# A change to a kernel

A Trainium2 kernel in raw Bass. Each change is traced through the code before it is run; then its result is given, and at the end why.

## The inputs

The reference program's inputs, by name, type and shape:

~~~text
L0_attn_x: float32 [4, 512, 256]
L0_attn_w_qa: float32 [256, 192]
L0_attn_q_norm_w: float32 [192]
L0_attn_w_qb: float32 [192, 3072]
L0_attn_w_kva: float32 [256, 128]
L0_attn_kv_norm_w: float32 [64]
L0_attn_w_kvb: float32 [64, 4096]
L0_attn_w_o: float32 [2048, 256]
L0_ffn_gate_w: float32 [64, 256]
L0_ffn_experts_w1: float32 [64, 176, 256]
L0_ffn_experts_w2: float32 [64, 256, 176]
L0_ffn_shared_gate_up: float32 [704, 256]
L0_ffn_shared_down: float32 [256, 352]
L1_attn_in_proj_w: float32 [1160, 256]
L1_attn_conv_w: float32 [512, 1, 4]
L1_attn_conv_b: float32 [512]
L1_attn_out_proj_w: float32 [256, 512]
L1_attn_A_log: float32 [8]
L1_attn_D_skip: float32 [512]
L1_attn_dt_bias: float32 [8]
L1_ffn_gate_w: float32 [704, 256]
L1_ffn_up_w: float32 [704, 256]
L1_ffn_down_w: float32 [256, 704]
L1_ffn_gate_s: float32 [704]
L1_ffn_up_s: float32 [704]
L1_ffn_down_s: float32 [256]
~~~

## The kernel

This version passes the check below. Parts that the changes do not touch are left out, as marked.

~~~python
import math
from contextlib import ExitStack
import numpy as np
import concourse.bass as bass
from concourse import mybir
F32 = mybir.dt.float32
BF16 = mybir.dt.bfloat16
ALU = mybir.AluOpType
ACT = mybir.ActivationFunctionType
AX = mybir.AxisListType
P = 128
BATCH, SEQ, DIM = 4, 512, 256
TOKENS = BATCH * SEQ
TILES = TOKENS // P
TB = SEQ // P
KC = DIM // P
HEADS, DN, DR, DV = 16, 128, 64, 128
QL, KVL = 192, 64
QL2 = QL - P
QE = KVL + DR
HG = 4
GROUPS = HEADS // HG
EXPERTS, EI, TOPK = 64, 176, 6
EA, EB = P, EI - P
ROWS = 2 * P
MAX_TILES = TOKENS * TOPK // ROWS + EXPERTS
LOOP_TILES = 8
PAIRS = LOOP_TILES // 2
ROW_SLOTS = 4
SPAN = TOKENS // 2
UPPER = EXPERTS * SPAN
FAR = 2 * UPPER + SPAN
# ... lines 33 to 38 left out
INTER = 704
FF_CHUNKS = [(128 * i, min(128, INTER - 128 * i)) for i in range((INTER + 127) // 128)]
ATT_SCALE = 1.0 / math.sqrt(DN + DR)
RMS_EPS, LN_EPS = 1e-6, 1e-5
START = 4
LOW = -3e38
N_MARKS = TOKENS // ROWS + MAX_TILES // LOOP_TILES
def build(nc, a, out):
    ctx = ExitStack()
    with ctx:
        def sb(name, shape, dt=F32):
            return ctx.enter_context(nc.sbuf_tensor(name, shape, dt))
        def sem(name):
            return ctx.enter_context(nc.semaphore(name))
        x = sb("x", [P, TILES, DIM])
        xnT = sb("xnT", [P, KC, TOKENS])
        tables = sb("tables", [P, 4 * P + TB * DR * 2 + 2 * SEQ + N_MARKS + EXPERTS])
        ident = tables[:, 0:P]
# ... lines 57 to 69 left out
        above = tables[:, o + N_MARKS:o + N_MARKS + EXPERTS]
# ... lines 71 to 73 left out
        stats = sb("stats", [P, TILES, 6])
        mv = sb("mv", [P, TILES, 2])
        rstd = sb("rstd", [P, TILES])
        rvar = sb("rvar", [P, TILES])
        w_a = sb("w_a", [P, KC, 3 * P])
        qn1 = sb("qn1", [P, 1])
        qn2 = sb("qn2", [QL2, 1])
        kvn = sb("kvn", [KVL, 1])
# ... lines 82 to 91 left out
        late = sb("late", [P, 2 * KC * INTER + len(FF_CHUNKS) * DIM])
# ... lines 93 to 95 left out
        r1 = sb("r1", [P, 9472])
        r2 = sb("r2", [P, 14336])
        w2buf = sb("w2buf", [P, 8 * DIM])
        weight = sb("weight", [P, TILES, TOPK])
        scratch = sb("scratch", [P, 1172])
# ... lines 101 to 107 stand in the diff
        returned = sent
        def carve(arena, at, shape, parts=P):
            n = int(np.prod(shape))
            ap = arena[0:parts, at:at + n]
            if len(shape) == 2:
                ap = ap.rearrange("p (a b) -> p a b", a=shape[0])
            if len(shape) == 3:
                ap = ap.rearrange("p (a b c) -> p a b c", a=shape[0], b=shape[1])
            return ap, at + n
        wqbT, e = carve(r1, 0, (HEADS, QL))
        wkvT, e = carve(r1, e, (2, HEADS, KVL))
        w_o, e = carve(r1, e, (HEADS, DIM))
# ... lines 120 to 126 stand in the diff
        OT, e = carve(r1, 0, (HEADS // 2, SEQ))
        QT0, e = carve(r1, e, (HG, SEQ))
# ... lines 129 to 132 left out
        prob3, _ = carve(w2buf, 0, (4, HG, P))
        wqe1, e = carve(r2, 0, (HEADS, QE))
        wqe2, e = carve(r2, e, (HEADS, QE))
        cq1, e = carve(r2, e, (SEQ,))
        cq2, e = carve(r2, e, (SEQ,))
# ... lines 138 to 140 left out
        sq, e = carve(r2, e, (3, SEQ))
# ... lines 142 to 150 left out
        taken, _ = carve(scratch, 0, (TB, EXPERTS))
        taken_pad, e = carve(scratch, e, (TB, EXPERTS + 2))
        comb, _ = carve(r2, 14080, (TB, EXPERTS))
        mask, e = carve(scratch, e, (TB, EXPERTS))
        top8, e = carve(scratch, e, (TB, 8))
        near8, e = carve(scratch, e, (TB, 8))
        rsum, e = carve(scratch, e, (TB,))
        before, e = carve(scratch, e, (TB + 1, EXPERTS))
# ... lines 159 to 165 left out
        n_tiles, e = carve(r2, e, (EXPERTS,))
        tile_end, e = carve(r2, e, (EXPERTS,))
        ended, e = carve(r2, e, (EXPERTS,))
        spread, e = carve(r2, e, (EXPERTS,))
        tile_exp, e = carve(r2, e, (1,))
        tile_got, e = carve(r2, e, (1,))
# ... lines 172 to 182 stand in the diff
        zs, e = carve(r2, e, (CH, SEQ))
        bcd, e = carve(r2, e, (TB, BCD))
# ... lines 185 to 201 left out
        fsl0, _ = carve(w2buf, TOPK * DIM, (SEQ,))
        fsl1 = w_a[:].rearrange("p k n -> p (k n)")[:, 0:SEQ]
        fsl = (fsl0, fsl1)
        negmax = sb("negmax", [P, 16])
# ... lines 206 to 221 stand in the diff
            eng.dma_start(dst, src).then_inc(loads[key], 16)
            n_load[key] = n_load.get(key, 0) + 16
# ... lines 224 to 240 stand in the diff
                load(sp, "ffn0", sdT[0:n, c, :], a["sdT"][lo:lo + n, :])
            load(sp, "mamba", w_in[:], a["w_in"].rearrange("(k p) n -> p k n", p=P))
# ... lines 243 to 248 left out
        def issue_late_loads(sp):
# ... lines 250 to 255 left out
            for dst, src in ((gate_s, "gate_s"), (up_s, "up_s")):
                load(sp, "ffn1", dst[:], a[src])
# ... lines 258 to 302 stand in the diff
                self.var = rvar[:, at:at + TB]
                self.rstd = rstd[:, at:at + TB]
        def norm_stats(dve, N, b, i):
            nc.vector.bn_stats(N.stats[:, i, :], x[:, b * TB + i, :]).then_inc(N.done["stat"], 1)
        def norm_variance(dve, N, b):
            done = NORM_STEPS * b + TB
            for i in range(TB):
                dve.wait_ge(N.done["stat"], done - TB + i + 1)
                nc.vector.bn_aggr(N.mv[:, i, :], N.stats[:, i, :]).then_inc(N.done["stat"], 1)
            dve.wait_ge(N.done["stat"], done + TB)
            nc.vector.tensor_scalar(N.var, N.mv[:, :, 1], LN_EPS, None, ALU.add).then_inc(N.done["stat"], 1)
            dve.wait_ge(N.done["stat"], done + TB + 1)
            nc.vector.reciprocal(N.var, N.var).then_inc(N.done["stat"], 1)
        def norm_root(act, N, b):
            act.wait_ge(N.done["stat"], NORM_STEPS * (b + 1))
            nc.scalar.activation(N.rstd, N.var, ACT.Sqrt).then_inc(N.done["root"], 1)
        def norm_apply(dve, N, b, to):
            dve.wait_ge(N.done["root"], b + 1)
            for i in range(TB):
                nc.vector.tensor_scalar(to[:, i, :], x[:, b * TB + i, :], N.mv[:, i, 0:1], N.rstd[:, i:i + 1],
                                        ALU.subtract, ALU.mult).then_inc(N.done["xn"], 1)
        def norm_tensor(pe, N, b, of, k, at=None):
            at = N.banks[k] if at is None else at
            pe.wait_ge(N.done["xn"], TB * (b + 1))
# ... lines 327 to 368 stand in the diff
        LAG = 3
        SCORE, TRANS, VALUE, QUERY = (0, 1, 2, 3), (4, 5), 6, 7
# ... lines 371 to 374 left out
        def need(eng, s, value):
            if value > 0:
                eng.wait_ge(s, value)
        def row_tokens(b):
            return slice(b * SEQ, (b + 1) * SEQ) if isinstance(b, int) else bass.ds(b * SEQ, SEQ)
# ... lines 380 to 384 left out
        def prob_at(i):
            return (prob01[:, 0], prob01[:, 1:3], prob2, prob3)[i]
# ... lines 387 to 392 stand in the diff
                                                xnT[:, k, row_tokens(b)], start=(k == 0), stop=(k == KC - 1))
                    last.then_inc(A["proj"], 1)
            def mean_squares(b, n):
                if n == 0:
                    pe.wait_ge(A["sq"], 3 * b + 3)
                    nc.tensor.matmul(bank[3][:], ones[:], sq[:, 0, :], start=True, stop=False)
                    nc.tensor.matmul(bank[3][:], ones[0:QL2, :], sq[0:QL2, 1, :], start=False, stop=True)\
                        .then_inc(A["ms"], 1)
                else:
                    pe.wait_ge(A["inv"], 4 * b + 1)
# ... lines 403 to 417 left out
            def q_transpose(i, at):
                for h in range(HG):
                    last = nc.tensor.transpose(bank[at][:, h * P:(h + 1) * P],
                                               qs[:, i, h * QE:(h + 1) * QE], ident)
                last.then_inc(A["qt"], 1)
# ... lines 423 to 434 stand in the diff
                    if i % 2:
                        pe.wait_ge(A["rope_v"], 2 * b + i // 2 + 1)
# ... lines 437 to 479 left out
            def slot(g, at, with_next):
                first, final = g % GROUPS == 0, at >= NU
# ... lines 482 to 524 left out
            def output(b, i):
# ... lines 526 to 528 left out
                    pe.wait_ge(A["res"], TB * b + i - 1)
                for c in range(HEADS // 2):
# ... lines 531 to 541 stand in the diff
                    for at in range(NU):
                        slot(b * GROUPS + hg, at, hg + 1 < GROUPS)
# ... lines 544 to 561 left out
        def att_scalar(act):
# ... lines 563 to 567 left out
            def root(b, n):
# ... lines 569 to 571 left out
                else:
                    nc.scalar.activation(rk[0:KVL, :], rk[0:KVL, :], ACT.Sqrt).then_inc(A["root"], 1)
            def row_values(b):
                act.wait_ge(A["vt"], b + 1)
                nc.scalar.copy(V.rearrange("p i c -> p (i c)"), bank[3][:, 0:TB * KVL]).then_inc(A["v"], 1)
            def q_copy(g, i, at):
                act.wait_ge(A["q"], TB * g + i + 1)
                nc.scalar.copy(qs[:, i, :], bank[at][:]).then_inc(A["qs"], 1)
            def qt_copy(g, i, at):
                act.wait_ge(A["qt"], TB * g + i + 1)
                nc.scalar.copy(QT[g % 2][:, :, i * P:(i + 1) * P],
                               bank[at][:].rearrange("p (h c) -> p h c", h=HG)).then_inc(A["qte"], 1)
# ... lines 584 to 589 stand in the diff
                i = u // HG
# ... lines 591 to 606 left out
            def slot(g, at, with_next):
# ... lines 608 to 617 left out
                if g >= GROUPS and g % GROUPS == 0:
                    if at == 4:
                        norm_evacuate(act, nc.scalar.copy, N1, g // GROUPS - 1, 0)
                    if at == 7:
# ... lines 622 to 630 stand in the diff
                more = b + 1 < BATCH
# ... lines 632 to 644 left out
        def att_vector(dve, route):
# ... lines 646 to 654 left out
            def inverse(b, n):
                r = rq if n == 0 else rk[0:KVL, :]
                dve.wait_ge(A["ms"], 2 * b + n + 1)
                nc.vector.tensor_scalar(r, bank[3][:] if n == 0 else bank[3][0:KVL, :], RMS_EPS, None, ALU.add)\
                    .then_inc(A["inv"], 1)
                dve.wait_ge(A["inv"], 4 * b + 2 * n + 1)
                nc.vector.reciprocal(r, r).then_inc(A["inv"], 1)
# ... lines 662 to 685 left out
            def route_slot(c, hg, at):
# ... lines 687 to 704 left out
                if hg == 1 and at == 12:
                    route.downward(c)
                if hg == 1 and at == 13:
# ... lines 708 to 713 stand in the diff
                    route.portions(c)
# ... lines 715 to 721 left out
            def inverse_sum(g, u):
                dve.wait_ge(A["exp"], NU * g + u + 1)
                nc.vector.reciprocal(rrow[:, u:u + 1], rowsum[:, u:u + 1]).then_inc(A["rr"], 1)
# ... lines 725 to 740 left out
            def slot(g, at):
                first = g % GROUPS == 0
# ... lines 743 to 757 left out
            def row(b):
                for hg in range(GROUPS):
                    g = b * GROUPS + hg
                    for at in range(NU):
# ... lines 762 to 764 left out
                        if b:
# ... lines 766 to 773 stand in the diff
            first_ropes(0)
            for b in range(BATCH):
# ... lines 776 to 798 left out
        def rope(api, eng, i, parts_done, n_parts, done, tmp):
# ... lines 800 to 806 left out
            api.tensor_tensor(ta, q[:, :, KVL:QE], c, ALU.mult).then_inc(parts_done, 1)
            api.tensor_tensor(tb[:, :, 0:half], q[:, :, KVL + half:QE], s1, ALU.mult).then_inc(parts_done, 1)
            api.tensor_tensor(tb[:, :, half:DR], q[:, :, KVL:KVL + half], s2, ALU.mult).then_inc(parts_done, 1)
# ... lines 810 to 817 stand in the diff
                pool.wait_ge(A["qs"], TB * g + i + 1)
                need(pool, A["rope_p"], n)
# ... lines 820 to 836 left out
                        send(b - 1, 2 * TB + u)
# ... lines 838 to 844 stand in the diff
        MCREDIT = ("tr", "trc", "up", "hid", "down", "ey")
# ... lines 846 to 851 stand in the diff
                t = TB * c + i
# ... lines 853 to 855 left out
            last.then_inc(R["lg"], 1)
        def route_counts(pe, c, at):
            pe.wait_ge(R["mask"], c + 1)
            chosen = mask.rearrange("p t e -> p (t e)")
            nc.tensor.matmul(bank[at][:, 0:TB * EXPERTS], le, chosen, start=True, stop=True)
            nc.tensor.matmul(bank[at][:, TB * EXPERTS:], ones[:], chosen, start=True, stop=True)\
                .then_inc(R["count"], 1)
# ... lines 863 to 865 left out
        class Route:
            def __init__(self, dve):
                self.dve = dve
                self.steps = 0
            def step(self, ins):
                self.steps += 1
                ins.then_inc(R["step"], 1)
                self.dve.wait_ge(R["step"], self.steps)
# ... lines 874 to 906 left out
            def ranks(self, c, at):
                nc.vector.tensor_tensor(key, before[:, 0:TB, :], bank[at][:, 0:TB * EXPERTS]
                                        .rearrange("p (t e) -> p t e", t=TB), ALU.add).then_inc(R["ranked"], 1)
                self.dve.wait_ge(R["ranked"], c + 1)
# ... lines 911 to 917 left out
            def nearest(self, c):
# ... lines 919 to 924 stand in the diff
            def shares(self, c):
                self.dve.wait_ge(R["exp"], c + 1)
# ... lines 927 to 939 left out
            def tiles_needed(self):
                step, V_ = self.step, nc.vector
# ... lines 942 to 947 left out
            def tile_places(self):
                step, V_ = self.step, nc.vector
# ... lines 950 to 954 left out
                step(V_.tensor_scalar(tile_at, tile_at, 1.0 * ROWS, None, ALU.mult))
                step(V_.tensor_scalar(tile_up, tile_at, 1.0 * SPAN, 1.0 * UPPER, ALU.is_ge, ALU.mult))
# ... lines 957 to 962 stand in the diff
                step, V_ = self.step, nc.vector
                marks = MAX_TILES // LOOP_TILES
                step(V_.tensor_tensor(ended[0:1, 0:marks], tile_end[0:1, EXPERTS - 1:EXPERTS]
                                      .to_broadcast([1, marks]), loop_marks[0:1, :], ALU.is_gt))
                step(V_.tensor_reduce(tile_exp0, ended[0:1, 0:marks], axis=AX.X, op=ALU.add))
# ... lines 968 to 980 stand in the diff
            pool.wait_ge(zeroed[h], 16 * ZERO_PARTS + 16)
        def send(c, n):
            t, k = TB * c + n // TOPK, n % TOPK
# ... lines 984 to 989 stand in the diff
                nc.gpsimd.indirect_dma_start(
# ... lines 991 to 997 stand in the diff
                nc.vector.scalar_tensor_tensor(out=x[:, t, :], in0=gath[t % 2][:, k, :],
                                               scalar=weight[:, t, k:k + 1], in1=x[:, t, :],
                                               op0=ALU.mult, op1=ALU.add).then_inc(M["used"], 1)
        LT8 = LOOP_TILES
        HALF = P // 2
        def steps_of(eng):
            eng.wait_ge(R["trips"], 1)
            return eng.value_load(trips[0:1, 0:1], min_val=EXPERTS // LT8, max_val=MAX_TILES // LT8)
        def last_step(eng):
            eng.wait_ge(R["trips"], 1)
            return eng.value_load(trips[0:1, 1:2], min_val=EXPERTS // LT8 - 1, max_val=MAX_TILES // LT8 - 1)
        def experts_sp(sp):
            steps = steps_of(sp)
            def rows(it, j):
                at = sp.value_load(tile_row[0:1, bass.ds(P + it * LT8 + j, 1)], min_val=0,
                                   max_val=FAR + SPAN - ROWS)
# ... lines 1014 to 1033 left out
        def experts_tensor(pe):
# ... lines 1035 to 1045 left out
            def tokens(q, t, k):
                c = (KC * t + k) * ROWS
                return eT[:, q % 2, c:c + ROWS]
            def up(it, q):
# ... lines 1050 to 1065 left out
            def down(it, q):
# ... lines 1067 to 1082 left out
            def step(it, with_next):
                for q in range(PAIRS):
                    if q + 1 < PAIRS:
                        turn(it, 2 * q + 2)
                        turn(it, 2 * q + 3)
                    elif with_next:
                        turn(it + 1, 0)
                        turn(it + 1, 1)
                    up(it, q)
                    if q:
                        down(it, q - 1)
                down(it, PAIRS - 1)
# ... lines 1095 to 1099 left out
        def experts_scalar(act):
            steps = steps_of(act)
            with act.Fori(0, steps) as it:
# ... lines 1103 to 1109 left out
                def store(q, t):
                    j = 2 * q + t
                    at = act.value_load(tile_row[0:1, bass.ds(P + it * LT8 + j, 1)], min_val=0,
                                        max_val=FAR + SPAN - ROWS)
                    act.wait_ge(M["ey"], LT8 * it + j + 1 + START)
                    act.dma_start(returned[bass.ds(at, ROWS), :].rearrange("(p o) c -> p (o c)", p=P),
                                  ey[:, 2 * (q % 2) + t, :]).then_inc(stored[q % 2], 16)
                for q in range(PAIRS):
                    hidden(q)
                    if q:
                        store(q - 1, 0)
# ... lines 1121 to 1129 stand in the diff
            def turned(it, j):
                q, t = j // 2, j % 2
                dve.wait_ge(M["tr"], LT8 * it + j + 1 + START)
                hold(dve, "dve", M["up"], LT8 * it + 2 * q - 2 + START)
                nc.vector.tensor_copy(eT[:, q % 2, t * KC * ROWS:(t + 1) * KC * ROWS], bank[t][:])\
# ... lines 1135 to 1141 stand in the diff
                for q in range(PAIRS):
                    if q + 1 < PAIRS:
                        turned(it, 2 * q + 2)
                        turned(it, 2 * q + 3)
                    elif with_next:
                        turned(it + 1, 0)
                        turned(it + 1, 1)
                    if q:
                        result(it, q - 1)
                result(it, PAIRS - 1)
# ... lines 1152 to 1187 left out
        def shared_silu(act, b, chunks):
            for c in chunks:
                lo, w = SH_CHUNKS[c]
                n = 3 * b + c
                act.wait_ge(M["sgate"], n + 1)
                need(act, M["shid"], n - 1)
                nc.scalar.activation(sgl[0:w, n % 2, :], bank[SGATE[n % 2]][0:w, :], ACT.Silu).then_inc(M["ssil"], 1)
        def shared_hidden(dve, b, chunks):
            need(dve, M["sdown"], TB * (b - 1))
            for c in chunks:
                lo, w = SH_CHUNKS[c]
                n = 3 * b + c
                dve.wait_ge(M["sup"], n + 1)
                dve.wait_ge(M["ssil"], n + 1)
                nc.vector.tensor_tensor(shid[0:w, b % 2, c, :], bank[SUP[n % 2]][0:w, :], sgl[0:w, n % 2, :], ALU.mult)\
                    .then_inc(M["shid"], 1)
        def shared_add(dve, b):
            for i in range(TB):
                t = TB * b + i
                dve.wait_ge(M["sdown"], t + 1)
                nc.vector.tensor_tensor(x[:, t, :], bank[SDOWN[b][i % 2]][:, 0:DIM], x[:, t, :], ALU.add)\
                    .then_inc(M["sacc"], 1)
# ... lines 1210 to 1308 left out
        def ssm_tensor(pe):
# ... lines 1310 to 1421 left out
            for b in range(BATCH):
# ... lines 1423 to 1426 left out
                def down(i):
# ... lines 1428 to 1760 left out
        def _(sp):
# ... lines 1762 to 1778 left out
            for g in range(BATCH):
                sp.wait_ge(F["res"], TB * (g + 1))
                sp.dma_start(out[g * SEQ:(g + 1) * SEQ, :].rearrange("(t p) c -> p t c", p=P),
                             x[:, TB * g:TB * (g + 1), :]).then_inc(loads["out"], 16)
            sp.wait_ge(loads["out"], 16 * BATCH)
        @block.gpsimd
        def _(pool):
            for s in [M[k] for k in MCREDIT]:
                pool.sem_inc(s, START)
            for s in stored:
# ... lines 1789 to 1823 stand in the diff
            shared_silu(act, 0, (0, 1))
# ... lines 1825 to 1828 left out
            route_exp(act, c)
# ... lines 1830 to 1856 stand in the diff
            c = BATCH - 1
            shared_hidden(dve, 0, (0, 1, 2))
# ... lines 1859 to 1877 left out
            shared_add(dve, 2)
# ... lines 1879 to 1915 stand in the diff
            norm_tensor(pe, N1, c, xn1, 0, 6)
# ... lines 1917 to 1922 stand in the diff
            shared_up(pe, 1, (1, 2))
# ... lines 1924 to 1928 left out
            shared_down(pe, 2)
# ... lines 1930 to 1946 stand in the diff
    future = np.where(r[None, :] > r[:, None], -1e30, 0.0)
# ... lines 1948 to 1951 left out
    inv = f(1.0) / np.power(f(10000.0), pos2 / f(DR)).astype(f)
    wavelen = f(2.0 * np.pi) / inv
    ramp = np.clip((f(1024) / wavelen - f(1.0)) / f(3.0), f(0), f(1)).astype(f)
    inv = (inv * (f(1.0) - ramp) + inv / f(16.0) * ramp).astype(f)
# ... lines 1956 to 1966 left out
def lay_out(i):
# ... lines 1968 to 1971 left out
    kr = w_kva[:, KVL:]
    w_a = np.concatenate([w_qa, kr[:, DR // 2:], kr[:, :DR // 2], w_kva], axis=1)
# ... lines 1974 to 2015 left out
~~~

## The check

Each version is built for the chip and then run in the instruction-level simulator with its race detector on. The run must end, and the outputs must be finite and agree with the reference within bounds. A version can fail by a data race, a semaphore race, a deadlock, NaN or inf, wrong values, a read of memory that it has not written, or a refusal by the build. The simulator fills memory that was never written with NaN and refuses most reads of bytes that still belong to an earlier tile.

## Change 1, to the kernel above

~~~diff
--- before.py
+++ after.py
@@ -101,7 +101,8 @@
         gath1 = sb("gath1", [P, TOPK, DIM])
         zeros = gath1[:].rearrange("p k c -> p (k c)")[:, 0:4 * DIM]
         slots = sb("slots", [P, TILES, TOPK], mybir.dt.uint32)
-        tile_row = sb("tile_row", [1, 2 * P], mybir.dt.int32)
+        tile_row = sb("tile_row", [1, 2 * P + 8], mybir.dt.int32)
+        least = sb("least", [P, 8])
         trips = sb("trips", [1, 2], mybir.dt.int32)
         assert LOOP_TILES * ROWS <= 2 * SPAN
         sent = nc.dram_tensor("sent", (FAR + SPAN, DIM), F32).ap()
@@ -120,7 +121,7 @@
         wvo, e = carve(spent, 0, (HEADS // 2, DIM))
         sguT, e = carve(spent, e, (KC, 2 * SHI))
         sdT, e = carve(spent, e, (3, DIM))
-        xn, _ = carve(r1, 0, (TILES, DIM))
+        xn, _ = carve(late, 0, (TILES, DIM))
         fgT, e = carve(late, 0, (KC, INTER))
         fuT, e = carve(late, e, (KC, INTER))
         fdT, e = carve(late, e, (len(FF_CHUNKS), DIM))
@@ -172,11 +173,14 @@
         tile_at, e = carve(r2, e, (1,))
         tile_up, e = carve(r2, e, (1,))
         tile_exp0, e = carve(r2, e, (1,), 1)
+        nearest_row, e = carve(r2, e, (1,), 8)
+        tile_need, e = carve(r2, e, (1,), 8)
         eraw, e = carve(r1, 0, (ROW_SLOTS, 2 * DIM))
         ey, e = carve(r1, e, (4, 2 * DIM))
         wc, _ = carve(w2buf, 0, (PAIRS, DIM))
         gath0, e = carve(w2buf, 0, (TOPK, DIM))
         gath = (gath0, gath1)
+        early, _ = carve(r1, (ROW_SLOTS + 4) * 2 * DIM, (TOPK - 1, TB, DIM))
         xnr, _ = carve(r2, 12288, (TB, DIM))
         xpad, e = carve(r2, 0, (CH, SEQ + TAPS - 1))
         cv, e = carve(r2, e, (CH, SEQ))
@@ -206,16 +210,15 @@
         rowsum = sb("rowsum", [P, 16])
         rrow = sb("rrow", [P, 16])
         bank = [ctx.enter_context(nc.psum_tensor(f"bank{i}", [P, 512], F32)) for i in range(8)]
-        passed = {k: sem(f"passed_{k}") for k in ("act", "dve", "pe")}
-        loads = {k: sem(f"load_{k}") for k in ("x", "tables", "prep", "attn", "ffn0", "mamba", "ffn1", "out")}
-        stage_done = [sem(f"stage_done{i}") for i in range(4)]
+        passed = dict.fromkeys(("act", "dve", "pe", "pool"), sem("passed"))
+        loads = {k: sem(f"load_{k}") for k in ("first", "x", "tables", "prep", "w_o", "ffn0", "mamba", "ffn1", "out")}
+        stage_done = sem("stage_done")
         def hold(eng, who, s, value):
             eng.wait_ge(s, value).then_inc(passed[who], 1)
         def stage_end(eng, n):
-            eng.drain().then_inc(stage_done[n % 4], 1)
+            eng.drain().then_inc(stage_done, 1)
         def stage_start(eng, n, engines=4):
-            if n:
-                eng.wait_ge(stage_done[(n - 1) % 4], engines * ((n - 1) // 4 + 1))
+            eng.wait_ge(stage_done, engines * n)
         block = ctx.enter_context(nc.Block())
         n_load = {}
         def load(eng, key, dst, src):
@@ -224,17 +227,20 @@
         def bcast(v, n):
             return v.rearrange("(o n) -> o n", o=1).broadcast_to([P, n])
         def issue_loads(sp):
+            tokens = a["x"].rearrange("(t p) c -> p t c", p=P)
+            load(sp, "first", x[:, 0:TB, :], tokens[:, 0:TB, :])
+            load(sp, "first", tables[:, 0:4 * P], a["tables"][:, 0:4 * P])
+            load(sp, "first", w_a[:], a["w_a"])
+            load(sp, "first", qn1[:], a["q_norm"].rearrange("(p o) -> p o", o=1)[0:P])
+            load(sp, "first", qn2[:], a["q_norm"].rearrange("(p o) -> p o", o=1)[P:QL])
+            load(sp, "first", kvn[:], a["kv_norm"].rearrange("(p o) -> p o", o=1))
+            load(sp, "x", x[:, TB:TILES, :], tokens[:, TB:TILES, :])
             load(sp, "prep", wqbT, a["w_qbT"])
             load(sp, "prep", wkvT, a["w_kvT"])
-            load(sp, "prep", w_o, a["w_o"].rearrange("(h p) n -> p h n", p=P))
-            load(sp, "x", x[:], a["x"].rearrange("(t p) c -> p t c", p=P))
-            load(sp, "tables", tables[:], a["tables"])
-            load(sp, "attn", w_a[:], a["w_a"])
-            load(sp, "attn", wqe1[:, :, KVL:QE], a["w_qr"][0:P])
-            load(sp, "attn", wqe2[0:QL2, :, KVL:QE], a["w_qr"][P:QL])
-            load(sp, "attn", qn1[:], a["q_norm"].rearrange("(p o) -> p o", o=1)[0:P])
-            load(sp, "attn", qn2[:], a["q_norm"].rearrange("(p o) -> p o", o=1)[P:QL])
-            load(sp, "attn", kvn[:], a["kv_norm"].rearrange("(p o) -> p o", o=1))
+            load(sp, "tables", tables[:, 4 * P:], a["tables"][:, 4 * P:])
+            load(sp, "tables", wqe1[:, :, KVL:QE], a["w_qr"][0:P])
+            load(sp, "tables", wqe2[0:QL2, :, KVL:QE], a["w_qr"][P:QL])
+            load(sp, "w_o", w_o, a["w_o"].rearrange("(h p) n -> p h n", p=P))
             load(sp, "ffn0", gateT[:], a["gateT"].rearrange("(k p) n -> p k n", p=P))
             load(sp, "ffn0", sguT, a["sguT"].rearrange("(k p) n -> p k n", p=P))
             for c, (lo, n) in enumerate(SH_CHUNKS):
@@ -258,45 +264,10 @@
             load(sp, "ffn1", down_s[:], bcast(a["down_s"], DIM))
         def loaded(eng, key):
             eng.wait_ge(loads[key], total_loads[key])
-        total_loads = {"x": 16, "tables": 16, "prep": 48, "attn": 96, "ffn0": 80, "mamba": 112, "ffn1": 112}
-        ln = {k: sem(f"ln_{k}") for k in ("stat", "root", "xn", "tr")}
-        def ln_stats(dve, n):
-            for t in range(TILES):
-                nc.vector.bn_stats(stats[:, t, :], x[:, t, :]).then_inc(ln["stat"], 1)
-            for t in range(TILES):
-                dve.wait_ge(ln["stat"], t + 1)
-                nc.vector.bn_aggr(mv[:, t, :], stats[:, t, :]).then_inc(ln["stat"], 1)
-            dve.wait_ge(ln["stat"], 2 * TILES)
-            nc.vector.tensor_scalar(rvar[:], mv[:, :, 1], LN_EPS, None, ALU.add).then_inc(ln["stat"], 1)
-            dve.wait_ge(ln["stat"], 2 * TILES + 1)
-            nc.vector.reciprocal(rvar[:], rvar[:]).then_inc(ln["stat"], 1)
-        def ln_vector(dve, n):
-            dve.wait_ge(ln["root"], n + 1)
-            for t in range(TILES):
-                nc.vector.tensor_scalar(xn[:, t, :], x[:, t, :], mv[:, t, 0:1], rstd[:, t:t + 1],
-                                        ALU.subtract, ALU.mult).then_inc(ln["xn"], 1)
-            for u in (1, 3, 5, 7):
-                ln_evacuate(dve, nc.vector.tensor_copy, n, u)
-        def ln_evacuate(eng, copy, n, u):
-            eng.wait_ge(ln["tr"], 8 * n + u + 1)
-            k, g = u % KC, u // KC
-            copy(xnT[:, k, g * SEQ:(g + 1) * SEQ], bank[u][:])
-        def ln_scalar(act, n):
-            act.wait_ge(ln["stat"], 2 * TILES + 2)
-            nc.scalar.activation(rstd[:], rvar[:], ACT.Sqrt).then_inc(ln["root"], 1)
-            for u in (0, 2, 4, 6):
-                ln_evacuate(act, nc.scalar.copy, n, u)
-        def ln_tensor(pe, n):
-            for u in range(8):
-                k, g = u % KC, u // KC
-                pe.wait_ge(ln["xn"], TILES * n + TB * (g + 1))
-                for i in range(TB):
-                    last = nc.tensor.transpose(bank[u][:, i * P:(i + 1) * P],
-                                               xn[:, TB * g + i, k * P:(k + 1) * P], ident)
-                last.then_inc(ln["tr"], 1)
+        total_loads = {"first": 96, "x": 16, "tables": 48, "prep": 32, "w_o": 16, "ffn0": 80, "mamba": 112, "ffn1": 112}
         class Norm:
-            def __init__(self, name, at, banks):
-                self.done = {k: sem(f"{name}_{k}") for k in ("stat", "root", "xn", "tr", "row")}
+            def __init__(self, name, at, banks, done=None):
+                self.done = done or {k: sem(f"{name}_{k}") for k in ("stat", "root", "xn", "tr", "row")}
                 self.banks = banks
                 self.stats = stats[:, at:at + TB, :]
                 self.mv = mv[:, at:at + TB, :]
@@ -327,42 +298,57 @@
             for i in range(TB):
                 last = nc.tensor.transpose(bank[at][:, i * P:(i + 1) * P], of[:, i, k * P:(k + 1) * P], ident)
             last.then_inc(N.done["tr"], 1)
-        def norm_evacuate(eng, copy, N, b, k, at=None):
+        def norm_evacuate(eng, copy, N, b, k, at=None, row="row"):
             at = N.banks[k] if at is None else at
             eng.wait_ge(N.done["tr"], KC * b + k + 1)
-            copy(xnT[:, k, row_tokens(b)], bank[at][:]).then_inc(N.done["row"], 1)
+            copy(xnT[:, k, row_tokens(b)], bank[at][:]).then_inc(N.done[row], 1)
         NORM_STEPS = 2 * TB + 2
+        N0 = [Norm("n0", 0, (6, 7))]
+        N0[0].done["row_v"] = sem("n0_row_v")
+        for b in range(1, BATCH):
+            N0.append(Norm("n0", TB * b, ((6, 7), (4, 5))[b % 2], N0[0].done))
         N1 = Norm("n1", 2 * TB, (6, 6))
         N2 = Norm("n2", 0, (6, 7))
         N3 = Norm("n3", TB, (6, 7))
         prep_w = sem("prep_w")
         consts = sem("consts")
-        def prep_tensor(pe):
+        prep_out = sem("prep_out")
+        def prep_queries(pe):
             loaded(pe, "prep")
+            pe.wait_ge(N0[0].done["row"], BATCH + 1)
+            pe.wait_ge(N0[0].done["row_v"], BATCH - 1)
             for h in range(HEADS):
                 c = (h % 8) * KVL
-                nc.tensor.matmul(bank[h // 8][:, c:c + KVL], wqbT[:, h, 0:P], wkvT[:, 0, h, :],
+                nc.tensor.matmul(bank[4 + h // 8][:, c:c + KVL], wqbT[:, h, 0:P], wkvT[:, 0, h, :],
                                  start=True, stop=True)
-                last = nc.tensor.matmul(bank[2 + h // 8][0:QL2, c:c + KVL], wqbT[:, h, P:QL], wkvT[:, 0, h, :],
+                last = nc.tensor.matmul(bank[6 + h // 8][0:QL2, c:c + KVL], wqbT[:, h, P:QL], wkvT[:, 0, h, :],
                                         start=True, stop=True)
             last.then_inc(prep_w, 1)
-            for h in range(HEADS):
-                c = (h % 2) * DIM
-                r = KVL * (h // 2 % 2)
-                last = nc.tensor.matmul(bank[4 + h // 4][r:r + KVL, c:c + DIM], wkvT[:, 1, h, :], w_o[:, h, :],
-                                        start=True, stop=True)
-            last.then_inc(prep_w, 1)
-        def prep_scalar(act):
+        VO_BANKS = (4, 5, 0, 1)
+        def prep_values(pe):
+            loaded(pe, "w_o")
+            pe.wait_ge(prep_out, 4)
+            pe.wait_ge(A["kr"], 1)
+            for m, at in enumerate(VO_BANKS):
+                for h in range(4 * m, 4 * m + 4):
+                    c = (h % 2) * DIM
+                    r = KVL * (h // 2 % 2)
+                    last = nc.tensor.matmul(bank[at][r:r + KVL, c:c + DIM], wkvT[:, 1, h, :], w_o[:, h, :],
+                                            start=True, stop=True)
+                last.then_inc(prep_w, 1)
+        def prep_queries_out(act):
             act.wait_ge(prep_w, 1)
             for m in range(2):
-                for dst, b, n in ((wqe1, 0, P), (wqe2[0:QL2], 2, QL2)):
+                for dst, b, n in ((wqe1, 4, P), (wqe2[0:QL2], 6, QL2)):
                     nc.scalar.copy(dst[:, 8 * m:8 * m + 8, 0:KVL],
-                                   bank[b + m][0:n, :].rearrange("p (h c) -> p h c", h=8))
-            act.wait_ge(prep_w, 2)
-            for m in range(4):
-                nc.scalar.copy(wvo[:, 2 * m:2 * m + 2, :], bank[4 + m][:].rearrange("p (h c) -> p h c", h=2))
+                                   bank[b + m][0:n, :].rearrange("p (h c) -> p h c", h=8)).then_inc(prep_out, 1)
+        def prep_values_out(act):
+            for m, at in enumerate(VO_BANKS):
+                act.wait_ge(prep_w, m + 2)
+                nc.scalar.copy(wvo[:, 2 * m:2 * m + 2, :], bank[at][:].rearrange("p (h c) -> p h c", h=2))\
+                    .then_inc(prep_out, 1)
         A = {k: sem(f"a_{k}") for k in
-             ("pad", "proj", "sq", "ms", "root", "inv", "cq", "kr", "rope_a", "kv", "vt", "v",
+             ("proj", "sq", "ms", "root", "inv", "cq", "kr", "rope_a", "kv", "vt", "v",
               "q", "qs", "rope_p", "rope_pa", "rope_v", "rope_va", "qt", "qte",
               "s", "max", "exp", "rr", "norm", "pt", "pte", "pv", "ote", "y", "res")}
         NU = HG * TB
@@ -387,6 +373,9 @@
         def att_tensor(pe):
             def project(b):
                 need(pe, A["exp"], NU * GROUPS * b)
+                if b == 0:
+                    pe.wait_ge(N0[0].done["row"], 1)
+                    pe.wait_ge(N0[0].done["row_v"], 1)
                 for m in range(3):
                     for k in range(KC):
                         last = nc.tensor.matmul(bank[m][:], w_a[:, k, m * P:(m + 1) * P],
@@ -423,12 +412,14 @@
             def first_queries(b):
                 g = GROUPS * b
                 if b == 0:
-                    pe.wait_ge(A["pad"], 2)
+                    pe.wait_ge(consts, 6)
                 pe.wait_ge(A["cq"], 2 * b + 2)
                 for i in range(TB):
                     if i >= 2:
                         pe.wait_ge(A["qs"], TB * g + i - 1)
                     q_product(g, i, 7 - i % 2)
+                if b == 0:
+                    prep_values(pe)
                 pe.wait_ge(A["kr"], b + 1)
                 pe.wait_ge(A["v"], b + 1)
                 for i in range(TB):
@@ -531,11 +522,28 @@
                     last = nc.tensor.matmul(bank[4 + i % 2][:, 0:DIM], OT[:, c, i * P:(i + 1) * P],
                                             wvo[:, c, :], start=(c == 0), stop=(c == HEADS // 2 - 1))
                 last.then_inc(A["y"], 1)
+            loaded(pe, "first")
+            for k in range(KC):
+                norm_tensor(pe, N0[0], 0, xn[:, 0:TB, :], k)
             project(0)
+            pe.wait_ge(consts, 2)
+            for b in (1, 2):
+                for k in range(KC):
+                    norm_tensor(pe, N0[b], b, xn[:, TB * b:TB * (b + 1), :], k)
             mean_squares(0, 0)
+            pe.wait_ge(N0[0].done["row"], 2)
+            pe.wait_ge(N0[0].done["row_v"], 2)
+            for k in range(KC):
+                norm_tensor(pe, N0[3], 3, xn[:, TB * 3:, :], k)
             mean_squares(0, 1)
+            prep_queries(pe)
             row_values(0)
+            loaded(pe, "tables")
+            pe.wait_ge(prep_out, 4)
             first_queries(0)
+            pe.wait_ge(prep_out, 8)
+            pe.wait_ge(consts, 4)
+            loaded(pe, "ffn0")
             for b in range(BATCH):
                 more = b + 1 < BATCH
                 for hg in range(GROUPS):
@@ -584,6 +592,8 @@
             def first_queries(b):
                 for i in range(TB):
                     q_copy(GROUPS * b, i, 7 - i % 2)
+                if b == 0:
+                    prep_values_out(act)
                 for i in range(TB):
                     qt_copy(GROUPS * b, i, 7 - i % 2)
             def exps(g, u):
@@ -622,9 +632,18 @@
                         norm_evacuate(act, nc.scalar.copy, N1, g // GROUPS - 1, 1)
                     if at == 15:
                         route_exp(act, g // GROUPS - 1)
+            norm_root(act, N0[0], 0)
+            norm_evacuate(act, nc.scalar.copy, N0[0], 0, 0)
+            for b in range(1, BATCH):
+                norm_root(act, N0[b], b)
             squares(0)
+            norm_evacuate(act, nc.scalar.copy, N0[1], 1, 0)
+            norm_evacuate(act, nc.scalar.copy, N0[2], 2, 0)
+            for k in range(KC):
+                norm_evacuate(act, nc.scalar.copy, N0[3], 3, k)
             root(0, 0)
             root(0, 1)
+            prep_queries_out(act)
             row_values(0)
             first_queries(0)
             for b in range(BATCH):
@@ -708,6 +727,8 @@
                     route.nearest(c)
                 if hg == 1 and at == 14:
                     route.places(c)
+                    if c == 0:
+                        route.farthest(c)
                 if hg == 1 and at == 15:
                     route.shares(c)
                 if hg == 2 and at == 8:
@@ -766,8 +787,24 @@
                             route_slot(b - 1, hg, at)
                 for at in range(NU, NU + LAG):
                     slot(b * GROUPS + GROUPS - 1, at)
+            loaded(dve, "first")
+            for i in range(TB):
+                norm_stats(dve, N0[0], 0, i)
+            norm_variance(dve, N0[0], 0)
+            norm_apply(dve, N0[0], 0, xn[:, 0:TB, :])
+            norm_evacuate(dve, nc.vector.tensor_copy, N0[0], 0, 1, row="row_v")
+            loaded(dve, "x")
+            for b in range(1, BATCH):
+                for i in range(TB):
+                    norm_stats(dve, N0[b], b, i)
+                norm_variance(dve, N0[b], b)
+            for b in range(1, BATCH):
+                norm_apply(dve, N0[b], b, xn[:, TB * b:TB * (b + 1), :])
+            norm_evacuate(dve, nc.vector.tensor_copy, N0[1], 1, 1, row="row_v")
+            norm_evacuate(dve, nc.vector.tensor_copy, N0[2], 2, 1, row="row_v")
+            inverse(0, 0)
+            loaded(dve, "tables")
             rope_keys(0)
-            inverse(0, 0)
             latents(0, 0)
             inverse(0, 1)
             latents(0, 1)
@@ -810,8 +847,8 @@
             eng.wait_ge(parts_done, n_parts)
             api.tensor_tensor(q[:, :, KVL:QE], ta, tb, ALU.add).then_inc(done, 1)
         def att_pool(pool):
-            nc.gpsimd.memset(wqe2[QL2:P], 0.0).then_inc(A["pad"], 1)
-            nc.gpsimd.memset(cq2[QL2:P], 0.0).then_inc(A["pad"], 1)
+            nc.gpsimd.memset(wqe2[QL2:P], 0.0).then_inc(consts, 1)
+            nc.gpsimd.memset(cq2[QL2:P], 0.0).then_inc(consts, 1)
             n = 0
             def turn(g, i):
                 nonlocal n
@@ -838,7 +875,7 @@
         R = {k: sem(f"r_{k}") for k in
              ("lg", "lgs", "step", "sub", "exp", "mask", "count", "ranked", "slots", "ends", "row", "trips")}
         M = {k: sem(f"m_{k}") for k in
-             ("sent", "tr", "trc", "up", "hid", "down", "ey", "out", "used",
+             ("sent", "tr", "trc", "up", "hid", "down", "ey", "back", "used",
               "sgate", "sup", "ssil", "shid", "sdown", "sacc")}
         ZERO_PARTS = 4
         zeroed = [sem(f"m_zeroed{h}") for h in range(2)]
@@ -846,6 +883,8 @@
         loaded_rows = [sem(f"m_rows{j}") for j in range(ROW_SLOTS)]
         loaded_pair = [sem(f"m_pair{q}") for q in range(PAIRS)]
         gathered = [sem(f"m_gath{j}") for j in range(2)]
+        gathered_early = [sem(f"m_early{j}") for j in range(3)]
+        ALL_BACK = 256
         def route_logits(pe, c, at):
             pe.wait_ge(N1.done["row"], KC * (c + 1))
             for i in range(TB):
@@ -919,6 +958,8 @@
                 for i in range(TB):
                     last = nc.vector.max(near8[:, i, :], key[:, i, :])
                 self.step(last)
+            def farthest(self, c):
+                self.step(nc.vector.tensor_reduce(least[:], near8.rearrange("p i k -> p k i"), axis=AX.X, op=ALU.min))
             def places(self, c):
                 nc.vector.tensor_scalar(slots[:, TB * c:TB * (c + 1), :], near8[:, :, 0:TOPK], -1.0, 1.0 * FAR,
                                         ALU.mult, ALU.add).then_inc(R["slots"], 1)
@@ -957,6 +998,12 @@
                 step(V_.tensor_tensor(tile_at, tile_at, tile_up, ALU.add))
                 step(V_.scalar_tensor_tensor(out=tile_at, in0=tile_exp, scalar=1.0 * SPAN, in1=tile_at,
                                              op0=ALU.mult, op1=ALU.add))
+                self.dve.wait_ge(R["row"], 1)
+                step(V_.tensor_reduce(nearest_row, bank[7][0:8, 2 * P:3 * P], axis=AX.X, op=ALU.min))
+                step(V_.tensor_scalar(spread[0:8], above[0:8], nearest_row, None, ALU.is_gt))
+                step(V_.tensor_tensor(spread[0:8], spread[0:8], n_tiles[0:8], ALU.mult))
+                step(V_.tensor_reduce(tile_need, spread[0:8], axis=AX.X, op=ALU.add))
+                step(V_.tensor_scalar(tile_need, tile_need, 4.0, None, ALU.add))
                 V_.tensor_scalar(tile_got, tile_exp, EXPERTS - 1.0, None, ALU.min).then_inc(R["ends"], 1)
                 self.dve.wait_ge(R["ends"], 1)
             def loop_counts(self):
@@ -968,13 +1015,14 @@
                 step(V_.tensor_copy(trips[0:1, 0:1], tile_exp0))
                 step(V_.tensor_scalar(tile_exp0, tile_exp0, -1.0, None, ALU.add))
                 step(V_.tensor_copy(trips[0:1, 1:2], tile_exp0))
-                self.dve.wait_ge(R["row"], 1)
-                V_.tensor_copy(tile_row[:], bank[7][0:1, 0:2 * P]).then_inc(R["trips"], 1)
+                self.dve.wait_ge(R["row"], 2)
+                V_.tensor_copy(tile_row[:], bank[7][0:1, 0:2 * P + 8]).then_inc(R["trips"], 1)
                 self.dve.wait_ge(R["trips"], 1)
         def tile_table(pe):
             pe.wait_ge(R["ends"], 1)
             nc.tensor.transpose(bank[7][0:1, 0:P], tile_got, ident)
-            nc.tensor.transpose(bank[7][0:1, P:2 * P], tile_at, ident).then_inc(R["row"], 1)
+            nc.tensor.transpose(bank[7][0:1, P:2 * P], tile_at, ident)
+            nc.tensor.transpose(bank[7][0:1, 2 * P:2 * P + 8], tile_need, ident[0:8, 0:8]).then_inc(R["row"], 1)
         def send_ready(pool, c):
             pool.wait_ge(R["slots"], c + 1)
             h = (c + 1) * SEQ > SPAN
@@ -984,6 +1032,24 @@
             nc.gpsimd.indirect_dma_start(
                 sent[:, :], bass.IndirectOffsetOnAxis(ap=slots[:, t, k:k + 1], axis=0),
                 xn1[:, n // TOPK, :], None).then_inc(M["sent"], 16)
+        def early_at(k, t):
+            return early[:, k, t, :] if k < TOPK - 1 else gath1[:, t, :]
+        def return_early(pool):
+            pool.wait_ge(R["trips"], 1)
+            for k in range(TOPK):
+                far = pool.value_load(tile_row[0:1, 2 * P + k:2 * P + k + 1], min_val=5, max_val=MAX_TILES + 4)
+                hold(pool, "pool", M["back"], far)
+                for t in range(TB):
+                    nc.gpsimd.indirect_dma_start(
+                        early_at(k, t), None, returned[:, :],
+                        bass.IndirectOffsetOnAxis(ap=slots[:, t, k:k + 1], axis=0)).then_inc(gathered_early[max(0, k - 3)], 16)
+        def return_early_add(dve, choices):
+            for k in choices:
+                dve.wait_ge(gathered_early[max(0, k - 3)], 16 * TB * (4 if k < 4 else 1))
+                for t in range(TB):
+                    need(dve, M["used"], TB * (k - 1) + t + 1)
+                    nc.vector.scalar_tensor_tensor(out=x[:, t, :], in0=early_at(k, t), scalar=weight[:, t, k:k + 1],
+                                                   in1=x[:, t, :], op0=ALU.mult, op1=ALU.add).then_inc(M["used"], 1)
         def return_pool(pool, t):
             need(pool, M["used"], TOPK * (t - 1))
             for k in range(TOPK):
@@ -991,7 +1057,7 @@
                     gath[t % 2][:, k, :], None, returned[:, :],
                     bass.IndirectOffsetOnAxis(ap=slots[:, t, k:k + 1], axis=0)).then_inc(gathered[t % 2], 16)
         def return_vector(dve, t):
-            dve.wait_ge(gathered[t % 2], 16 * TOPK * (t // 2 + 1))
+            dve.wait_ge(gathered[t % 2], 16 * TOPK * ((t - TB) // 2 + 1))
             for k in range(TOPK):
                 if k:
                     dve.wait_ge(M["used"], TOPK * t + k)
@@ -1121,9 +1187,10 @@
                         store(q - 1, 1)
                 store(PAIRS - 1, 0)
                 store(PAIRS - 1, 1)
+            shared_silu(act, 3, (2,))
             for p in range(2):
                 hold(act, "act", stored[p], 16 * (LT8 // 2) * steps + 16)
-            act.sem_inc(M["out"], 1)
+            act.sem_inc(M["back"], ALL_BACK)
         stored = [sem(f"m_stored{p}") for p in range(2)]
         def experts_vector(dve):
             last_it = last_step(dve)
@@ -1135,7 +1202,7 @@
                     .then_inc(M["trc"], 1)
             def result(it, q):
                 dve.wait_ge(M["down"], PAIRS * it + q + 1 + START)
-                hold(dve, "dve", stored[q % 2], 16 * (LT8 // 2) * it + 32 * (q // 2) + 16)
+                dve.wait_ge(stored[q % 2], 16 * (LT8 // 2) * it + 32 * (q // 2) + 16).then_inc(M["back"], 2)
                 for t in range(2):
                     nc.vector.tensor_copy(ey[:, 2 * (q % 2) + t, :], bank[4 + 2 * (q % 2) + t][:]).then_inc(M["ey"], 1)
             def step(it, with_next):
@@ -1789,35 +1856,25 @@
                 pool.sem_inc(s, 16)
             nc.gpsimd.memset(zeros, 0.0).then_inc(consts, 1)
             nc.gpsimd.memset(ones[:], 1.0).then_inc(consts, 1)
-            loaded(pool, "tables")
+            loaded(pool, "first")
             nc.gpsimd.tensor_copy(identb[:], ident).then_inc(consts, 1)
             nc.gpsimd.tensor_copy(futureb[:], future).then_inc(consts, 1)
-            stage_end(pool, 0)
-            stage_end(pool, 1)
-            stage_start(pool, 2)
+            pool.wait_ge(consts, 4)
+            loaded(pool, "tables")
             att_pool(pool)
             send_ready(pool, BATCH - 1)
             for n in range(TB * TOPK):
                 send(BATCH - 1, n)
             loaded(pool, "ffn1")
             scale_down(pool)
-            pool.wait_ge(M["out"], 1)
-            for i in range(TB):
-                return_pool(pool, i)
-            stage_end(pool, 2)
-            stage_end(pool, 3)
-            stage_start(pool, 4)
+            return_early(pool)
+            pool.wait_ge(M["back"], ALL_BACK)
+            stage_end(pool, 0)
+            stage_end(pool, 1)
+            stage_start(pool, 2)
             ssm_pool(pool)
-            stage_end(pool, 4)
         @block.scalar
         def _(act):
-            prep_scalar(act)
-            loaded(act, "attn")
-            stage_end(act, 0)
-            stage_start(act, 1)
-            ln_scalar(act, 0)
-            stage_end(act, 1)
-            stage_start(act, 2)
             att_scalar(act)
             c = BATCH - 1
             norm_root(act, N1, c)
@@ -1830,27 +1887,18 @@
             shared_silu(act, 2, (0, 1, 2))
             shared_silu(act, 3, (0, 1))
             experts_scalar(act)
-            shared_silu(act, 3, (2,))
-            stage_end(act, 2)
-            stage_start(act, 3)
+            stage_end(act, 0)
+            stage_start(act, 1)
             norm_root(act, N2, 0)
             norm_evacuate(act, nc.scalar.copy, N2, 0, 0)
             loaded(act, "mamba")
             nc.scalar.activation(a_neg[:], a_log[:], ACT.Exp).then_inc(S["aneg"], 1)
-            stage_end(act, 3)
-            stage_start(act, 4)
+            stage_end(act, 1)
+            stage_start(act, 2)
             loaded(act, "ffn1")
             ssm_scalar(act)
-            stage_end(act, 4)
         @block.vector
         def _(dve):
-            loaded(dve, "x")
-            ln_stats(dve, 0)
-            stage_end(dve, 0)
-            stage_start(dve, 1)
-            ln_vector(dve, 0)
-            stage_end(dve, 1)
-            stage_start(dve, 2)
             route = Route(dve)
             route.begin()
             att_vector(dve, route)
@@ -1879,37 +1927,27 @@
             route.shares(c)
             route.portions(c)
             experts_vector(dve)
+            shared_hidden(dve, 3, (2,))
+            return_early_add(dve, range(4))
+            shared_add(dve, 3)
             for k in range(TOPK):
                 route.weigh(c, k)
-            shared_hidden(dve, 3, (2,))
-            return_vector(dve, 0)
-            shared_add(dve, 3)
-            for i in range(1, TB):
-                return_vector(dve, i)
-            stage_end(dve, 2)
-            stage_start(dve, 3)
+            return_early_add(dve, range(4, TOPK))
+            stage_end(dve, 0)
+            stage_start(dve, 1)
             for i in range(TB):
-                dve.wait_ge(M["used"], TOPK * (i + 1))
+                dve.wait_ge(M["used"], TB * (TOPK - 1) + i + 1)
                 norm_stats(dve, N2, 0, i)
             norm_variance(dve, N2, 0)
             norm_apply(dve, N2, 0, xnr)
             norm_evacuate(dve, nc.vector.tensor_copy, N2, 0, 1)
-            stage_end(dve, 3)
-            stage_start(dve, 4)
+            stage_end(dve, 1)
+            stage_start(dve, 2)
             loaded(dve, "mamba")
             loaded(dve, "ffn1")
             ssm_vector(dve)
-            stage_end(dve, 4)
         @block.tensor
         def _(pe):
-            prep_tensor(pe)
-            stage_end(pe, 0)
-            stage_start(pe, 1)
-            loaded(pe, "tables")
-            ln_tensor(pe, 0)
-            stage_end(pe, 1)
-            stage_start(pe, 2)
-            loaded(pe, "ffn0")
             att_tensor(pe)
             c = BATCH - 1
             shared_up(pe, 0, (0, 1))
@@ -1917,6 +1955,7 @@
             norm_tensor(pe, N1, c, xn1, 1, 7)
             shared_up(pe, 0, (2,))
             route_logits(pe, c, 6)
+            nc.tensor.transpose(bank[7][0:8, 2 * P:3 * P], least[:], ident).then_inc(R["row"], 1)
             shared_up(pe, 1, (0,))
             pe.wait_ge(R["lgs"], BATCH)
             route_counts(pe, c, 6)
@@ -1930,17 +1969,16 @@
             experts_tensor(pe)
             shared_up(pe, 3, (2,))
             shared_down(pe, 3)
-            stage_end(pe, 2)
-            stage_start(pe, 3)
+            stage_end(pe, 0)
+            stage_start(pe, 1)
             for k in range(KC):
                 norm_tensor(pe, N2, 0, xnr, k)
-            stage_end(pe, 3)
-            stage_start(pe, 4)
+            stage_end(pe, 1)
+            stage_start(pe, 2)
             loaded(pe, "mamba")
             loaded(pe, "ffn1")
             pe.wait_ge(F["scaled"], len(FF_CHUNKS))
             ssm_tensor(pe)
-            stage_end(pe, 4)
 def shape_tables():
     r = np.arange(P)
     ident = np.eye(P, dtype=np.float32)
~~~

### Trace

1. Hunks in order.
- `tile_row` grows to 264 int32; `least` is new; `xn` moves from `r1` to `late`; `nearest_row`, `tile_need` and `early` are carved.
- `passed` becomes one semaphore and `stage_done` becomes one instead of four; `stage_start` waits `engines * n`.
- Loads are regrouped ("first", "w_o"), with new totals.
- The `ln_*` code goes; `N0` norms replace it, with a separate `row_v`.
- The prep matmuls move to banks 4..7, then 4, 5, 0, 1, counted by `prep_w` and `prep_out`.
- `A["pad"]` becomes `consts`.
- The attention starts on PE, ACT and DVE take in the norms and prep.
- `farthest`, `tile_need` and a third transpose into bank 7 appear.
- `return_early`, `return_early_add` and `M["back"]` replace the stage-end gather for block 0.
- Stages are renumbered 0..2; gpsimd issues two ends in a row.

2. Loads. "first" has x, tables, w_a, qn1, qn2, kvn: 6 × 16 = 96. "tables" has three: 48. "prep" has two: 32. "w_o" has one: 16. All waits use full totals, so a partial mixture of DMA increments cannot satisfy them.

3. Do the N0 transposes overwrite a bank still being read? Block 0 uses banks 6 and 7; block 1 uses 4 and 5; block 2 uses 6 and 7; block 3 uses 4 and 5. Before block 2, `project(0)` has waited for `row` 1 and `row_v` 1. Before block 3 PE waits for 2 and 2. ACT evacuates 1+1+1+2 = 5 and DVE 1+1+1 = 3. `prep_queries` waits for `BATCH + 1` = 5 and `BATCH - 1` = 3, which are exactly those totals. The two counters have one producer each, so the waits are unambiguous.

4. Prep outputs. `prep_queries_out` makes four copies, so `prep_out` reaches 4; PE waits for 4 before `first_queries` and in `prep_values`. Banks 0 and 1 are reused after `A["cq"]` 2 and `A["kr"]` 1. ACT runs four `q_copy`, then `prep_values_out`, then `qt_copy`; PE issues products, `prep_values`, then transposes. The orders agree, and `prep_out` 8 closes the four value copies. The readers of banks 0 and 1 lie in left-out lines.

5. Can the opening deadlock? DVE applies block 0, evacuates k=1, then does blocks 1..3, then `inverse(0, 0)`. PE transposes blocks 1 and 2 after `project(0)` and needs only DVE's `xn`. ACT does the roots, then `squares(0)`, which needs the projection, then evacuates. `consts` reaches 4 from two memsets and two copies, then 6 from `att_pool`. No cycle appears.

6. `xn` in `late` covers 16 × 256 = 4096 columns. `late` has 2·2·704 + 6·256 = 4352, so it fits. The late loads that overwrite it are guarded in left-out lines.

7. Who writes `least` before the PE transpose? `farthest(0)` does, in block 0's route. DVE's later N1 work for block 3 precedes the `row` wait in `route_logits`, which precedes the transpose. Bank 7's earlier N1 content is evacuated by that same wait. `R["row"]` is 1 there and 2 after `tile_table`; PE alone produces both. `tile_need` is [8,1], transposed with `ident[0:8, 0:8]` to [1,8], a legal form.

8. Is the early gather late enough? Before a result for pair n (from 0), DVE waits for all earlier same-parity stores, then adds 2 to `back`. At 2(n+1), tiles through pair n-2 are stored: 2(n-1) tiles. The pool waits for need + 4, so 2(n+1) - 4 ≥ need. ACT's 256 comes after every store, hence after every DVE increment, so it closes the case where need + 4 exceeds the DVE total. `early` ends at 4096 + 5120 = 9216 of 9472 in `r1`, clear of `eraw` and `ey`. The group for k<4 is awaited at 16·4·4 = 256, its whole count; k=4 and k=5 have their own counters at 64.

9. `M["used"]` ends at 24 after the early adds. `need(dve, M["used"], TB * (k - 1) + t + 1)` orders choice k of tile t behind choice k-1. `return_pool` at t=5 needs 24, so reuse of `gath1` waits for the k=5 adds. `gathered` starts from t=4 with count 96, matching `(t - TB) // 2`.

10. `passed` is shared among engines, but no printed line waits on it.

11. `stage_done`. Old code: `stage_done[(n - 1) % 4]` is a separate counter per stage, so gpsimd running ahead with two ends filled two counters. New code: `eng.drain().then_inc(stage_done, 1)` always feeds the one counter, and gpsimd executes `stage_end(pool, 0)` and `stage_end(pool, 1)` with no `stage_start(pool, 1)` between. Can `stage_start(act, 1)`, a wait for 4, pass with one engine missing? After ACT adds 256 to `M["back"]`, gpsimd contributes 2 and ACT contributes 1. PE ends stage 0 after `shared_down(pe, 3)`: that is 4. DVE can still have the last two adds of `shared_add(dve, 3)`, six `weigh` calls and the last early adds, and its end is not counted. Equally, DVE's end plus one of ACT or PE can make 4. So the wait for 4 is met by different sets among five increments, nothing ordering gpsimd's second one behind the stage-1 waits.

12. Does another line close it? `stage_start(.., 2)` waits for 8, the total of 2 per engine, and is unambiguous. For data at stage 1, `norm_root` waits N2's `stat`, PE waits `xn`, and the evacuations wait `tr`; these protect the stage-1 buffers seen. Nothing makes the wait for 4 itself deterministic. The Trainium skill says the engines synchronise only through semaphores, so no hidden order between those drains helps.

13. Weighing. The norm, prep and early-gather counts hold. The remaining finding is the merged `stage_done`, reached after the experts on every run, with gpsimd's second increment unordered with the waits for 4. The data appears protected by other semaphores, so wrong values are less likely than a semaphore race report. The forecast is a semaphore race.

Verdict before the run: it fails with a semaphore race (chance of passing: 27 in 100).

### Result

The version failed with a semaphore race.

~~~text
SemaphoreRace: DVE (I-6754) increments semaphore 110:stage_done from 4 to 5 and is not ordered after Activation (I-3226)'s wait for it >= 4, which can be met by Pool (I-1402) (incremented it to 2), Pool (I-1403) (incremented it to 3), PE (I-11705) (incremented it to 4) and also by Pool (I-1402) (incremented it to 2), PE (I-11705) (incremented it to 4) and this update: on hardware the wait may pass after either.
~~~

## Trying a fix

Step 11 found it: Pool's increments of `stage_done` to 2 and 3 are `stage_end(pool, 0)` and `stage_end(pool, 1)`, so PE's makes 4 before DVE's, from 4 to 5. Pool's second end must follow all four stage-0 ends; `stage_start(pool, 1)` supplies that.

~~~diff
--- before.py
+++ after.py
@@ -1871,4 +1871,5 @@
             pool.wait_ge(M["back"], ALL_BACK)
             stage_end(pool, 0)
+            stage_start(pool, 1)
             stage_end(pool, 1)
             stage_start(pool, 2)
~~~

Each engine's stage-1 increment now follows its own wait for 4, so only the four stage-0 ends can meet that wait, and 8 stays the full total. No deadlock appears: ACT, PE and DVE reach their stage-0 ends without further work from Pool, whose gathers are already issued. The remaining risk is a fault in the later Mamba part, in left-out lines such as the `gathered` and `M["used"]` counts that the first message could hide. Chance of passing: 83 in 100.

The patched version passed the check.

The run confirms that the stage barriers now pass the check; the patched version was not run on a chip. The patch cures the fault and keeps the merged counter. Pool does no work between its two later waits, so no printed overlap is lost. Separate counters per stage, as in the kernel before the change, would also serve, at the price of the merging.

## Why change 1 failed

A cumulative wait is sound when an increment it does not count is ordered after the wait, or after all the increments it did count. Before the change the counters were indexed `n % 4`, so an early end for the next stage went to another semaphore and could not stand in for a missing engine.

On a chip the barrier could open early. Printed stage-1 work has its own waits (`stat`, `xn`, `tr`), but placement of `a_neg` is left out, so data harm is unclear and not run.

The trace in hindsight. Step 11 decided it, and it holds.

Step 5 is false in two details. "needs only DVE's `xn`" omits `pe.wait_ge(consts, 2)`, which stands before the transposes of blocks 1 and 2; Pool's two memsets supply it. "ACT does the roots, then `squares(0)`" followed by "then evacuates" misplaces block 0: its evacuation follows the first root and precedes the other three, and `project(0)` needs it. Neither creates a cycle in the printed lines.

Steps 4 and 6 leave bank readers and late loads to left-out lines; the patched version keeps those changes and passes. Step 12's claim that other semaphores protect the stage-1 buffers seen is not settled by the result.

To carry over. When per-stage semaphores are merged into one cumulative counter, check whether any engine can signal the later stage before all the ends of the earlier one are in, with nothing that orders this signal after the earlier wait; its early increment can stand in for a missing engine's in that wait.
